# A change to a kernel

A Trainium2 kernel in Tile for eight cores. Each change is traced through the code before it is run; then its result is given, and at the end why.

## The inputs

From the reference program:

~~~python
kernel_name = 'mk_flamingo_gated_d1_seqx_r4_610644'
~~~

The reference program's inputs, by name, type and shape, before any split over the cores:

~~~text
x: bfloat16 [1, 2048, 256]
ctx_1024: bfloat16 [1, 1601, 256]
g_xattn: bfloat16 [1]
g_ffn: bfloat16 [1]
L0_xattn_Wq: bfloat16 [256, 32]
L0_xattn_bq: bfloat16 [32]
L0_xattn_Wk: bfloat16 [256, 32]
L0_xattn_bk: bfloat16 [32]
L0_xattn_Wv: bfloat16 [256, 32]
L0_xattn_bv: bfloat16 [32]
L0_xattn_Wo: bfloat16 [32, 256]
L0_xattn_bo: bfloat16 [256]
L0_ffn_router_w: bfloat16 [256, 8]
L0_ffn_router_b: bfloat16 [8]
L0_ffn_w1: bfloat16 [8, 256, 1024]
L0_ffn_b1: bfloat16 [8, 1024]
L0_ffn_w2: bfloat16 [8, 1024, 256]
L0_ffn_b2: bfloat16 [8, 256]
~~~

## The kernel

This version passes the check below.

~~~python
import concourse.bass as bass
import concourse.tile as tile
from concourse import mybir
from concourse.dve_ops import TENSOR_ADD_SAT
from concourse.masks import make_identity
from concourse.kernels.custom_comms.mesh import tile_mesh_allgather_device, tile_mesh_alltoall_device
F32 = mybir.dt.float32
BF16 = mybir.dt.bfloat16
ACTF = mybir.ActivationFunctionType
ALU = mybir.AluOpType
AX = mybir.AxisListType
ENG = mybir.EngineType
S = 2048
SK = 1601
D = 256
NT = 13
E = 8
DFF = 1024
TOPK = 512
SCALE = 1.0 / (32.0 ** 0.5)
GROUPS = [list(range(8))]
NPASS = 6
SUM_LO, SUM_HI = 1e-20, 1e20
LOCAL = 577
KW = [128, 128, 128, 128, 128, 65]
CAP = 64
YW = 258
KWJ = [128, 128, 128, 128, 65] + [128] * 8
def input_shard_spec():
    return {"x": (None, ("core_a", "core_b", "hbm"), None)}
def kernel(tc, ins, outs):
    nc = tc.nc
    out = outs[0]
    ins = {k: v[:] for k, v in ins.items()}
    x = ins["x"][0]
    ctx = ins["ctx_1024"][0]
    with tc.sbuf_pool(name="const", bufs=1) as cp, \
            tc.sbuf_pool(name="work", bufs=2) as wp, \
            tc.manual_schedule(engines={ENG.PE, ENG.Activation, ENG.DVE, ENG.SP, ENG.Pool}):
        body(tc, nc, ins, out, x, ctx, cp, wp)
def body(tc, nc, ins, out, x, ctx, cp, wp):
    with tc.psum_pool(name="ps_h", bufs=2) as ps_h, \
            tc.psum_pool(name="ps_o", bufs=1) as ps_o, \
            tc.psum_pool(name="ps_m", bufs=1) as ps_m:
        x_sb = cp.tile([128, 2, D], BF16, name="x_sb")
        c_sb = cp.tile([128, 6, D], BF16, name="c_sb")
        wqkv = cp.tile([128, 3, 2, 32], BF16, name="wqkv")
        brow = cp.tile([1, 2, 32], BF16, name="brow")
        bvb = cp.tile([128, 32], BF16, name="bvb")
        wo = cp.tile([33, D], BF16, name="wo")
        gl = cp.tile([128, 2], BF16, name="gl")
        wr_b = cp.tile([128, 2, E], BF16, name="wr_b")
        rb_b = cp.tile([128, E], BF16, name="rb_b")
        b1n = cp.tile([64, 128], BF16, name="b1n")
        b2 = cp.tile([E, D], BF16, name="b2")
        warm = cp.tile([128, 1], F32, name="warm")
        dummy = cp.tile([128, 512], BF16, name="dummy")
        idb = cp.tile([128, 128], BF16, name="idb")
        mask = cp.tile([128, 8, 128], BF16, name="mask")
        def make_mask(name, off):
            m8 = cp.tile([128, 8], BF16, name=name)
            nc.gpsimd.memset(m8[:], 1.0)
            pat = [[-32, 2], [-4, 4]]
            v = m8[:].rearrange("p (a b) -> p a b", a=2)
            nc.gpsimd.affine_select(out=v, in_=v, pattern=pat, compare_op=ALU.is_ge, fill=0.0, base=-1 - off, channel_multiplier=1)
            pat = [[32, 2], [4, 4]]
            nc.gpsimd.affine_select(out=v, in_=v, pattern=pat, compare_op=ALU.is_ge, fill=0.0, base=4 + off, channel_multiplier=-1)
            return m8
        make_identity(nc, idb[:])
        m8 = make_mask("m8", 0)
        nc.gpsimd.dma_start(out=brow[:, 0], in_=ins["L0_xattn_bq"].unsqueeze(0))
        nc.gpsimd.dma_start(out=brow[:, 1], in_=ins["L0_xattn_bk"].unsqueeze(0))
        nc.vector.memset(warm[:], 0.0)
        nc.vector.memset(dummy[:], 0.0)
        wqa = cp.tile([128, 2, 2, 4, 32], BF16, name="wqa")
        nc.vector.memset(wqa[:], 0.0)
        rows = cp.tile([128, 2, 4, 32], BF16, name="rows")
        nc.vector.memset(rows[:], 0.0)
        nc.vector.memset(rows[0:1, 1, :, 0:1], 1.0)
        qpad = cp.tile([128, 4, 32], BF16, name="qpad")
        nc.vector.memset(qpad[:], 0.0)
        ones = cp.tile([128, 128], BF16, name="ones")
        nc.vector.memset(ones[:], 1.0)
        vas = [cp.tile([128, n, 8, 5], BF16, name=f"va{i}") for i, n in enumerate((4, 1))]
        for v in vas:
            nc.vector.memset(v[:], 1.0)
        kvo = cp.tile([128, 168], BF16, name="kvo")
        nc.vector.memset(kvo[:, 128:168], 1.0)
        kvg = cp.tile([128, 8, 168], BF16, name="kvg")
        ev = cp.tile([128, 8, 2], F32, name="ev")
        tha = cp.tile([128, 8, 2], F32, name="tha")
        ya = cp.tile([128, 8, YW], BF16, name="ya")
        yc = cp.tile([128, 8, D], BF16, name="yc")
        opened = tc.collective(replica_groups=GROUPS, shared_outs=[kvg[:], ev[:], tha[:], ya[:], yc[:]], sems=6)
        cc = opened.__enter__()
        def gather(i, dst, src, pattern):
            cc.remote_dma_broadcast_einops(dst, src, remote_sem=cc.sems[i], repeat=pattern)
            cc.wait_inc(cc.sems[i], 16, acquire=[dst])
        nc.scalar.dma_start(out=wqkv[:, 0], in_=ins["L0_xattn_Wq"].rearrange("(k p) c -> p k c", p=128))
        nc.scalar.dma_start(out=wqkv[:, 1], in_=ins["L0_xattn_Wk"].rearrange("(k p) c -> p k c", p=128))
        nc.scalar.activation(warm[:], warm[:], ACTF.Exp)
        nc.sync.dma_start(out=x_sb[:, 0], in_=x[0:128])
        nc.sync.dma_start(out=c_sb[:, 0:2], in_=ctx[0:256].rearrange("(t p) d -> p t d", p=128))
        nc.sync.dma_start(out=c_sb[:, 2:4], in_=ctx[256:512].rearrange("(t p) d -> p t d", p=128))
        nc.scalar.dma_start(out=wqkv[:, 2], in_=ins["L0_xattn_Wv"].rearrange("(k p) c -> p k c", p=128))
        nc.scalar.dma_start(out=bvb[:], in_=ins["L0_xattn_bv"].partition_broadcast(128))
        pid = nc.sync.partition_id()
        nc.sync.dma_start(out=c_sb[:, 4], in_=ctx[bass.ds(pid * 128 + LOCAL, 128)])
        nc.sync.dma_start(out=c_sb[0:65, 5], in_=ctx[512:LOCAL])
        nc.sync.dma_start(out=x_sb[:, 1], in_=x[128:256])
        w1 = [cp.tile([128, 2, DFF], BF16, name=f"w1_{e}") for e in range(E)]
        w2 = [cp.tile([128, 8, D], BF16, name=f"w2_{e}") for e in range(E)]
        def load_w1(e):
            nc.sync.dma_start(out=w1[e][:], in_=ins["L0_ffn_w1"][e].rearrange("(k p) f -> p k f", p=128))
        nc.sync.dma_start(out=b1n[:], in_=ins["L0_ffn_b1"].rearrange("e (f p) -> (e f) p", p=128))
        nc.sync.dma_start(out=wo[0:32], in_=ins["L0_xattn_Wo"])
        nc.sync.dma_start(out=wo[32:33], in_=ins["L0_xattn_bo"].unsqueeze(0))
        nc.sync.dma_start(out=gl[:, 0:1], in_=ins["g_xattn"].partition_broadcast(128))
        nc.sync.dma_start(out=gl[:, 1:2], in_=ins["g_ffn"].partition_broadcast(128))
        nc.sync.dma_start(out=wr_b[:], in_=ins["L0_ffn_router_w"].rearrange("(k p) e -> p k e", p=128))
        nc.sync.dma_start(out=rb_b[:], in_=ins["L0_ffn_router_b"].partition_broadcast(128))
        nc.sync.dma_start(out=b2[:], in_=ins["L0_ffn_b2"])
        def load_weights():
            for e in range(E):
                load_w1(e)
            for e in range(E):
                nc.sync.dma_start(out=w2[e][:], in_=ins["L0_ffn_w2"][e].rearrange("(f p) d -> p f d", p=128))
        nc.vector.tensor_copy(mask[:], m8[:].unsqueeze(2).to_broadcast([128, 8, 128]))
        mhalf = cp.tile([128, 1], F32, name="mhalf")
        nc.gpsimd.memset(mhalf[:], -0.5)
        idf = cp.tile([128, 128], F32, name="idf")
        dsel = cp.tile([128, 16], BF16, name="dsel")
        dth = cp.tile([128, 16], F32, name="dth")
        thm = cp.tile([128, 1], F32, name="thm")
        dc = cp.tile([128, NPASS], F32, name="dc")
        thr = cp.tile([128, NPASS + 1], F32, name="thr")
        io16 = cp.tile([128, 16], F32, name="io16")
        mean_w = cp.tile([128, 128], BF16, name="mean_w")
        ots = [cp.tile([33, 128], BF16, name=f"ot{t}") for t in range(2)]
        cu = cp.tile([128, NPASS, 17], F32, name="cu")
        io64 = cp.tile([128, CAP], BF16, name="io64")
        tri = cp.tile([128, 128], BF16, name="tri")
        yg = cp.tile([128, YW], BF16, name="yg")
        def late_constants():
            make_identity(nc, idf[:])
            nc.gpsimd.iota(io16[:], [[1, 16]], base=1, channel_multiplier=0, allow_small_or_imprecise_dtypes=True)
            nc.gpsimd.memset(mean_w[:], 1.0 / D)
            for t in range(2):
                nc.gpsimd.memset(ots[t][32:33], 1.0)
        def gate_constants():
            for i in range(NPASS):
                nc.gpsimd.memset(cu[:, i], 17.0 ** -(i + 1))
            nc.gpsimd.iota(io64[:], [[1, CAP]], base=1, channel_multiplier=0, allow_small_or_imprecise_dtypes=True)
            nc.gpsimd.memset(tri[:], 1.0)
            nc.gpsimd.affine_select(out=tri[:], in_=tri[:], pattern=[[1, 128]], compare_op=ALU.is_ge, fill=0.0, base=0, channel_multiplier=-1)
            nc.gpsimd.memset(yg[:, D:YW], 0.0)
        def search_constants():
            with nc.allow_low_precision("0 and 1"):
                nc.vector.tensor_reduce(dsel[:], idb[:].rearrange("p (r n) -> p n r", n=16), AX.X, ALU.add)
            nc.vector.tensor_tensor(dth[:], dsel[:], io16[:], ALU.mult)
            nc.vector.tensor_reduce(thm[:], dth[:], AX.X, ALU.add)
            for i in range(NPASS):
                d = (17.0 ** -(i + 2) if i + 1 < NPASS else 0.0) - 17.0 ** -(i + 1)
                nc.vector.tensor_scalar(dc[:, i:i + 1], thm[:], d, None, ALU.mult)
            nc.vector.tensor_scalar(thr[:, 0:1], thm[:], 1.0 / 17.0, None, ALU.mult)
        def stats(src, between=None):
            st = wp.tile([128, 6], F32, name="st", tag="st")
            mv = wp.tile([128, 2], F32, name="mv", tag="mv")
            nc.vector.bn_stats(st[:], src)
            nc.vector.bn_aggr(mv[:], st[:])
            if between is not None:
                between()
            rs = wp.tile([128, 1], F32, name="rs", tag="rs")
            ve = wp.tile([128, 1], F32, name="ve", tag="ve")
            nc.vector.tensor_scalar(ve[:], mv[:, 1:2], 1e-5, None, ALU.add)
            nc.gpsimd.tensor_tensor(rs[:], ve[:], mhalf[:], ALU.pow)
            return mv, rs
        cols = cp.tile([128, 2], F32, name="cols")
        xnt = cp.tile([128, 2, 2, 128], BF16, name="xnt")
        qbd = [cp.tile([128, 8, 128], BF16, name=f"qbd{t}") for t in range(2)]
        def qnorm(t):
            mv, rs = stats(x_sb[:, t])
            xn = wp.tile([128, D], BF16, name="xn", tag="xn")
            nc.vector.tensor_scalar(xn[:], x_sb[:, t], mv[:, 0:1], rs[:, 0:1], ALU.subtract, ALU.mult)
            return xn
        def qtr(t, xn):
            pxt = ps_m.tile([128, 2, 128], BF16, name="pxt", tag="m")
            for k in range(2):
                nc.tensor.transpose(pxt[:, k], xn[:, k * 128:(k + 1) * 128], idb[:])
            nc.vector.tensor_copy(xnt[:, t], pxt[:])
        def qproj(t):
            pq = ps_m.tile([128, 128], F32, name="pq", tag="m")
            for k in range(2):
                nc.tensor.matmul(pq[:], lhsT=wqa[:, 0, k].rearrange("p g r -> p (g r)"), rhs=xnt[:, t, k], start=k == 0, stop=k == 1)
            qt = wp.tile([128, 128], BF16, name="qt", tag="qt")
            nc.vector.tensor_scalar(qt[:], pq[:], cols[:, 0:1], None, ALU.add)
            qheads(t, qt)
        def qheads(t, qt):
            for a in range(2):
                hs = slice(4 * a, 4 * a + 4)
                nc.vector.tensor_tensor(qbd[t][:, hs], qt[:].unsqueeze(1).to_broadcast([128, 4, 128]), mask[:, hs], ALU.mult)
            if t == 1:
                m2 = make_mask("m2", 64)
                nc.gpsimd.tensor_tensor(m2[:], m2[:], m8[:], ALU.add)
                nc.gpsimd.tensor_tensor(qrow[:], qt[:].unsqueeze(1).to_broadcast([128, 8, 128]), m2[:].unsqueeze(2).to_broadcast([128, 8, 128]), ALU.mult)
        qrow = cp.tile([128, 8, 128], BF16, name="qrow")
        ct = [cp.tile([128, 6, 128], BF16, name=f"ct{k}") for k in range(2)]
        kts = [cp.tile([128, n], BF16, name=f"kt{i}") for i, n in enumerate((256, 256, 65))]
        ctf = [c[:].rearrange("p t q -> p (t q)") for c in ct]
        def kv_tr(js, act=False, pair=None):
            n = len(js)
            w = sum(KW[j] for j in js)
            o = js[0] * 128
            ptrs = [ps_h.tile([128, n * 128], BF16, name="ptr", tag="h") if pair is None else pair[:, k] for k in range(2)]
            for k in range(2):
                for i, j in enumerate(js):
                    nc.tensor.transpose(ptrs[k][:, i * 128:i * 128 + KW[j]], c_sb[0:KW[j], j, k * 128:(k + 1) * 128], idb[0:KW[j], 0:KW[j]])
            for k in range(2):
                ptr = ptrs[k]
                if act and k == 1:
                    nc.scalar.copy(ctf[1][:, o:o + w], ptr[:, 0:w])
                else:
                    nc.vector.tensor_copy(ctf[k][:, o:o + w], ptr[:, 0:w])
        def kv_k(pool, tag, js, dst, act=False):
            w = sum(KW[j] for j in js)
            o = js[0] * 128
            pk = pool.tile([128, w], F32, name="pk", tag=tag)
            for k in range(2):
                nc.tensor.matmul(pk[:], lhsT=wqa[:, 1, k].rearrange("p g r -> p (g r)"), rhs=ctf[k][:, o:o + w], start=k == 0, stop=k == 1)
            if act:
                nc.scalar.activation(dst, pk[:], ACTF.Identity, bias=cols[:, 1:2])
                yield
            c = 0
            for d in dst:
                n = d.shape[-1]
                nc.vector.tensor_scalar(d, pk[:, c:c + n], cols[:, 1:2], None, ALU.add)
                c += n
                yield
        def kv_v(pool, tag, js, dst):
            n = len(js)
            w = KW[js[0]]
            pv = pool.tile([128, n, 32], F32, name="pv", tag=tag)
            for i, j in enumerate(js):
                for k in range(2):
                    nc.tensor.matmul(pv[0:w, i], lhsT=ct[k][:, j, 0:w], rhs=wqkv[:, 2, k], start=k == 0, stop=k == 1)
            nc.vector.tensor_tensor(
                dst, pv[0:w, 0:n].rearrange("p t (h d) -> p t h d", h=8),
                bvb[0:w].rearrange("p (h d) -> p h d", h=8).unsqueeze(1).to_broadcast([w, n, 8, 4]), ALU.add)
        def ktile(j):
            return kts[j // 2][:, j % 2 * 128:j % 2 * 128 + KWJ[j]] if j < 5 else kvg[:, j - 5, 0:128]
        def vtile(j, h):
            return vas[j // 4][0:KWJ[j], j % 4, h] if j < 5 else kvg[:, j - 5, 128 + 5 * h:133 + 5 * h]
        x1 = cp.tile([128, 2, D], F32, name="x1")
        xbs = [cp.tile([128, D], BF16, name=f"xb{t}") for t in range(2)]
        p_all = cp.tile([128, 2, E], F32, name="p_all")
        xtb = cp.tile([128, 2, 2, 128], BF16, name="xtb")
        tg = cp.tile([128, 2], F32, name="tg")
        wr = cp.tile([128, 2, E], F32, name="wr")
        rb = cp.tile([128, E], F32, name="rb")
        b1c = cp.tile([128, 64], F32, name="b1c")
        def scores(ps_s, t, j, mid=None):
            w = KWJ[j]
            s = ps_s.tile([128, 2, 512], F32, name="s", tag="s")
            for half in range(2):
                if half and mid is not None:
                    next(mid)
                nc.tensor.matmul(s[0:w, half], lhsT=ktile(j),
                                 rhs=qbd[t][:, 4 * half:4 * half + 4].rearrange("p h q -> p (h q)"), start=True, stop=True)
            return expo(s, w)
        def expo(s, w):
            ex = wp.tile([128, 8, 128], BF16, name="ex", tag="ex", bufs=4)
            nc.scalar.activation(ex[0:w].rearrange("p h q -> p (h q)"), s[0:w].rearrange("p a b -> p (a b)"), ACTF.Exp, scale=SCALE)
            return ex
        def scores_pair(ps_s, js):
            ss = [ps_s.tile([128, 2, 512], F32, name="s", tag="s") for _ in js]
            for i, j in enumerate(js):
                for half in range(2):
                    g = 64 * i + 32 * half
                    nc.tensor.matmul(ss[i][:, half], lhsT=ktile(j)[g:g + 32],
                                     rhs=qrow[g:g + 32, 4 * half:4 * half + 4].rearrange("p h q -> p (h q)"), start=True, stop=True)
            return [expo(s, 128) for s in ss]
        def av(o, ex, j, first, last):
            w = KWJ[j]
            for h in range(8):
                nc.tensor.matmul(o[:, h], lhsT=ex[0:w, h], rhs=vtile(j, h), start=first and h == 0,
                                 stop=last and h == 7, skip_group_check=True)
        okc = cp.tile([128, 2], F32, name="okc")
        oks = cp.tile([128, 2, 8], F32, name="oks")
        okb = cp.tile([128, 1], BF16, name="okb")
        flag = cp.tile([1, 1], mybir.dt.int32, name="flag")
        def okay_sums(t, o):
            nc.vector.tensor_scalar(oks[:, t], sums[:, t], SUM_LO, None, ALU.is_ge)
            nc.vector.scalar_tensor_tensor(oks[:, t], sums[:, t], SUM_HI, oks[:, t], ALU.is_le, ALU.mult, accum_out=okc[:, t:t + 1])
        def true_max(t):
            negm = wp.tile([128, 8], F32, name="negm", tag="negm")
            part = wp.tile([128, 4], F32, name="part", tag="part")
            for h in range(8):
                for c, keys in enumerate((kts[0][:], kts[1][:], kts[2][:], kvg[:, 0:4, 0:128], kvg[:, 4:8, 0:128])):
                    pm = ps_h.tile([128, 512], F32, name="pm", tag="h")
                    w = keys.free_size()
                    nc.tensor.matmul(pm[:, 0:w], lhsT=qbd[t][:, h], rhs=keys, start=True, stop=True)
                    d = negm[:, h:h + 1] if c == 0 else part[:, c - 1:c]
                    nc.vector.tensor_reduce(d, pm[:, 0:w], AX.X, ALU.max)
                for c in range(4):
                    nc.vector.tensor_tensor(negm[:, h:h + 1], negm[:, h:h + 1], part[:, c:c + 1], ALU.max)
            nc.vector.tensor_scalar(negm[:], negm[:], -1.0, None, ALU.mult)
            hilo = wp.tile([128, 8, 33], BF16, name="hilo", tag="hilo")
            nc.vector.memset(hilo[:], 0.0)
            nc.vector.tensor_copy(hilo[:, :, 0], negm[:])
            nc.vector.tensor_tensor(hilo[:, :, 32], negm[:], hilo[:, :, 0], ALU.subtract)
            for a in range(2):
                pr = ps_m.tile([33, 4, 128], F32, name="pr", tag="m")
                for i in range(4):
                    nc.tensor.matmul(pr[:, i], lhsT=hilo[:, 4 * a + i], rhs=idb[:], start=True, stop=True)
                d = qbd[t][0:33, 4 * a:4 * a + 4]
                nc.vector.tensor_tensor(d, d, pr[:], ALU.add)
        sums = cp.tile([128, 2, 8], F32, name="sums")
        mine = cp.tile([128, 2], F32, name="mine")
        def post(t, o, full=False):
            r = wp.tile([128, 8], F32, name="r", tag="r")
            nc.vector.tensor_copy(sums[:, t], o[:, :, 4])
            nc.vector.reciprocal(r[:], sums[:, t])
            on = wp.tile([128, 8, 4], BF16, name="on", tag="on")
            nc.vector.tensor_tensor(on[:], o[:, :, 0:4], r[:].unsqueeze(2).to_broadcast([128, 8, 4]), ALU.mult)
            yield
            pt = ps_m.tile([32, 128], BF16, name="pt", tag="m")
            nc.tensor.transpose(pt[:], on[:].rearrange("p h d -> p (h d)"), idb[:])
            nc.vector.tensor_copy(ots[t][0:32], pt[:])
            yield
            pp = ps_m.tile([128, D], F32, name="pp", tag="m")
            nc.tensor.matmul(pp[:], lhsT=ots[t][:], rhs=wo[:], start=True, stop=True)
            nc.vector.scalar_tensor_tensor(x1[:, t], pp[:], tg[:, 0:1], x_sb[:, t], ALU.mult, ALU.add)
            mv, rs = stats(x1[:, t])
            yield
            px = ps_m.tile([128, 2, 128], F32, name="px", tag="m")
            for k in range(2):
                nc.tensor.transpose(px[:, k], x1[:, t, k * 128:(k + 1) * 128], idf[:])
            xtf = wp.tile([128, 2, 128], F32, name="xtf", tag="xtf")
            nc.vector.tensor_copy(xtf[:], px[:])
            xb = xbs[t]
            nc.vector.tensor_scalar(xb[:], x1[:, t], mv[:, 0:1], rs[:, 0:1], ALU.subtract, ALU.mult)
            yield
            pl = ps_m.tile([128, E], F32, name="pl", tag="m")
            for k in range(2):
                nc.tensor.matmul(pl[:], lhsT=xtf[:, k], rhs=wr[:, k], start=k == 0, stop=k == 1)
            if t == 0:
                yield
            if t == 0 or full:
                pxb = ps_h.tile([128, 2, 128], BF16, name="pxb", tag="h")
                for k in range(2):
                    nc.tensor.transpose(pxb[:, k], xb[:, k * 128:(k + 1) * 128], idb[:])
                nc.vector.tensor_copy(xtb[:, t], pxb[:])
            if t == 0:
                yield
            lg = wp.tile([128, E], F32, name="lg", tag="lg")
            nc.vector.scalar_tensor_tensor(lg[:], pl[:], rs[:, 0:1], rb[:], ALU.mult, ALU.add)
            nm = wp.tile([128, 1], F32, name="nm", tag="nm")
            nc.vector.tensor_reduce(nm[:], lg[:], AX.X, ALU.max, negate=True)
            ss = wp.tile([128, 1], F32, name="ss", tag="ss")
            nc.scalar.activation(lg[:], lg[:], ACTF.Exp, bias=nm[:], accum_out=ss[:])
            rr = wp.tile([128, 1], F32, name="rr", tag="rr")
            nc.vector.reciprocal(rr[:], ss[:])
            nc.vector.tensor_scalar(p_all[:, t], lg[:], rr[:], None, ALU.mult)
        h1 = {}
        todo1 = [(0, g) for g in range(16)]
        cnt = [0]
        def bank(name):
            cnt[0] += 1
            if ps_y is None:
                return (ps_m if cnt[0] % 3 == 0 else ps_h).tile([128, 512], F32, name=name, tag="m" if cnt[0] % 3 == 0 else "h")
            if cnt[0] % 2:
                return ps_h.tile([128, 512], F32, name=name, tag="h")
            return ps_y.tile([128, 512], F32, name=name, tag="y")
        ps_y = None
        def mm1(eng, hbank=False, ph=None):
            if not todo1:
                return
            t, g = todo1.pop(0)
            e, fq = divmod(g, 2)
            if fq == 0:
                h1[t, e] = cp.tile([128, 8, 128], BF16, name=f"h1_{t}_{e}")
            if ph is None:
                ph = ps_h.tile([128, 512], F32, name="ph", tag="h") if hbank else bank("ph")
            mm1_group(t, g, eng, ph)
        def mm1_group(t, g, eng, ph):
            e, fq = divmod(g, 2)
            ht = h1[t, e]
            ph = ph[:].rearrange("p (a b) -> p a b", a=4)
            for i in range(4):
                f = fq * 4 + i
                for k in range(2):
                    nc.tensor.matmul(ph[:, i], lhsT=w1[e][:, k, f * 128:(f + 1) * 128], rhs=xtb[:, t, k], start=k == 0, stop=k == 1)
            b = b1c[:, g * 4:g * 4 + 4]
            if eng[0] == "v":
                nc.vector.custom_op(TENSOR_ADD_SAT, out=ht[:, fq * 4:fq * 4 + 4], in0=ph,
                                    in1=b[:].unsqueeze(2).to_broadcast([128, 4, 128]), s0=float("inf"), s1=0.0)
            else:
                for i in range(4):
                    nc.scalar.activation(ht[:, fq * 4 + i], ph[:, i], ACTF.Relu, bias=b[:, i:i + 1])
        def wcopy(i, copy=nc.vector.tensor_copy):
            for k in range(2):
                copy(wqa[:, i, k, :, 1:17].rearrange("p (a h) c -> p a h c", a=2),
                                      wqkv[:, i, k].rearrange("p (h c) -> p h c", h=2).unsqueeze(1).to_broadcast([128, 2, 2, 16]))
        def brows(i):
            nc.vector.tensor_copy(rows[0:1, i, :, 1:17].rearrange("o (a h) c -> o a h c", a=2), brow[:, i].rearrange("o (h c) -> o h c", h=2).unsqueeze(1).to_broadcast([1, 2, 2, 16]))
        with tc.psum_pool(name="ps_s", bufs=2) as ps_s:
            pd = ps_m.tile([128, 512], F32, name="pd", tag="m")
            def spin(p, n, w=512):
                for i in range(n):
                    nc.tensor.matmul(p[:, 0:w], lhsT=dummy[:, 0:128], rhs=dummy[:, 0:w], start=True, stop=True)
            spin(pd, 4)
            pxr = ps_s.tile([128, 2, 128], BF16, name="pxr", tag="s")
            for k in range(2):
                nc.tensor.transpose(pxr[:, k], x_sb[:, 0, k * 128:(k + 1) * 128], idb[:])
            xrt = cp.tile([128, 2, 128], BF16, name="xrt")
            mv, rs = stats(x_sb[:, 0], lambda: nc.vector.tensor_copy(xrt[:], pxr[:]))
            spin(pd, 1)
            pw = ps_o.tile([128, 32], F32, name="pw", tag="o")
            for k in range(2):
                nc.tensor.matmul(pw[:], lhsT=ones[:], rhs=wqkv[:, 0, k], start=k == 0, stop=k == 1)
            csb = cp.tile([128, 32], F32, name="csb")
            nc.scalar.copy(csb[:], pw[:])
            pqn = ps_m.tile([128, 32], F32, name="pqn", tag="m")
            for k in range(2):
                nc.tensor.matmul(pqn[:], lhsT=xrt[:, k], rhs=wqkv[:, 0, k], start=k == 0, stop=k == 1)
            brows(0)
            qu = cp.tile([128, 32], F32, name="qu")
            nc.vector.scalar_tensor_tensor(qu[:], csb[:], mv[:, 0:1], pqn[:], ALU.mult, ALU.subtract)
            wcopy(1, nc.scalar.copy)
            nc.vector.tensor_scalar(qpad[:, 0:2, 1:17], qu[:].rearrange("p (h c) -> p h c", h=2), rs[:, 0:1], None, ALU.mult)
            brows(1)
            kv_tr([0, 1], act=True)
            pcol = ps_o.tile([128, 2], F32, name="pcol", tag="o")
            def bcol(c):
                nc.tensor.matmul(pcol[:, c:c + 1], lhsT=rows[:, c].rearrange("o g r -> o (g r)"), rhs=ones[:, 0:1], start=True, stop=True)
                return lambda: nc.vector.tensor_copy(cols[:, c:c + 1], pcol[:, c:c + 1])
            bcol(0)()
            pd2 = ps_s.tile([128, 512], F32, name="pd2", tag="s")
            spin(pd2, 1, 320)
            pq = ps_m.tile([128, 128], BF16, name="pq", tag="m")
            nc.tensor.transpose(pq[:], qpad[:].rearrange("p g r -> p (g r)"), idb[:])
            qt = wp.tile([128, 128], BF16, name="qt", tag="qt")
            nc.vector.tensor_scalar(qt[:], pq[:], -1.0, cols[:, 0:1], ALU.mult, ALU.add)
            def k0(j):
                pk = ps_s.tile([128, 128], F32, name="pk", tag="s")
                for k in range(2):
                    nc.tensor.matmul(pk[:], lhsT=wqa[:, 1, k].rearrange("p g r -> p (g r)"), rhs=ct[k][:, j], start=k == 0, stop=k == 1)
                return lambda: nc.scalar.activation(kts[0][:, j * 128:(j + 1) * 128], pk[:], ACTF.Identity, bias=cols[:, 1:2])
            bcol(1)()
            ka = k0(0)
            kb = k0(1)
            qheads(0, qt)
            ka()
            kb()
            kv_tr([2, 3], act=True)
            seq = [(0, j) for j in range(NT)] + [(1, j) for j in (4, 0, 1, 2, 3, 5, 6, 7, 8, 9, 10, 11, 12)]
            sh = [ps_m.tile([128, 512], F32, name="sa", tag="m"), ps_s.tile([128, 512], F32, name="sb", tag="s")]
            ex0 = wp.tile([128, 8, 128], BF16, name="ex", tag="ex", bufs=4)
            for a in range(2):
                nc.tensor.matmul(sh[a][:], lhsT=ktile(0), rhs=qbd[0][:, 4 * a:4 * a + 4].rearrange("p h q -> p (h q)"), start=True, stop=True)
                nc.scalar.activation(ex0[:, 4 * a:4 * a + 4].rearrange("p h q -> p (h q)"), sh[a][:], ACTF.Exp, scale=SCALE)
            pto = ps_o.tile([128, 2, 256], BF16, name="pto", tag="o")
            kv_tr([4, 5], pair=pto)
            next(kv_k(ps_h, "h", [2, 3], [kts[1][:]]))
            exs = {0: ex0, 1: scores(ps_s, 0, 1)}
            k45 = kv_k(ps_h, "h", [4, 5], [kvo[:, 0:128], kts[2][:]])
            next(k45)
            exs[2] = scores(ps_s, 0, 2)
            kv_v(ps_o, "o", [4], kvo[:, 128:168].rearrange("p (t h d) -> p t h d", t=1, h=8)[:, :, :, 0:4])
            gather(0, kvg[:], kvo[:], "R p f -> S p R f")
            nc.vector.memset(w1[0][:, 0, 0:1], 0.0)
            load_weights()
            kv_v(ps_m, "m", [0, 1, 2, 3], vas[0][:, :, :, 0:4])
            next(k45)
            wcopy(0)
            late_constants()
            o = {}
            gen = None
            for n, (t, j) in enumerate(seq):
                first, last = n % NT == 0, n % NT == NT - 1
                if first:
                    o[t] = ps_o.tile([128, 8, 5], F32, name="o", tag="o")
                if n == 12:
                    av(o[t], exs.pop(n), j, first, last)
                    gen = post(0, o[0])
                    next(gen)
                if n == 0:
                    exs[3] = scores(ps_s, *seq[3])
                if 1 < n <= 15:
                    exs[n + 2] = scores(ps_s, *seq[n + 2], mid=gen if n >= 13 else None)
                if n == 16:
                    next(gen)
                if n in (17, 19, 21, 23):
                    exs[n + 1], exs[n + 2] = scores_pair(ps_s, [seq[n + 1][1], seq[n + 2][1]])
                if n <= 17 and n != 12:
                    av(o[t], exs.pop(n), j, first, last)
                if n in (19, 21, 23, 25):
                    for i in (n - 1, n):
                        av(o[t], exs.pop(i), seq[i][1], False, i == 25)
                if n == 2:
                    kv_v(ps_m, "m", [5], vas[1][0:65, :, :, 0:4])
                    xn1 = qnorm(1)
                if n == 5:
                    qtr(1, xn1)
                if n == 6:
                    qproj(1)
                if n == 7:
                    nc.vector.tensor_copy(wr[:], wr_b[:])
                    nc.vector.tensor_copy(rb[:], rb_b[:])
                    search_constants()
                if n == 8:
                    gate_constants()
                    pcs = ps_m.tile([128, E], F32, name="pcs", tag="m")
                    for k in range(2):
                        nc.tensor.matmul(pcs[:], lhsT=mean_w[:], rhs=wr_b[:, k], start=k == 0, stop=k == 1)
                    nc.vector.tensor_tensor(wr[:], wr[:], pcs[:].unsqueeze(1).to_broadcast([128, 2, E]), ALU.subtract)
                if n == 10:
                    pb1 = ps_m.tile([128, 64], BF16, name="pb1", tag="m")
                    nc.tensor.transpose(pb1[:], b1n[:], idb[0:64, 0:64])
                    nc.vector.tensor_copy(b1c[:], pb1[:])
                if n == 10:
                    nc.scalar.activation(tg[:], gl[:], ACTF.Tanh)
                if n in (12, 17):
                    next(gen, None)
                if n == 16:
                    okay_sums(0, o[0])
                if n == 25:
                    gen = post(1, o[1])
                    next(gen)
                if n >= 16 and n != 24:
                    mm1("v" if n < 24 else "a", hbank=n >= 24)
                if n in (19, 21, 23):
                    mm1("v")
        def spread(ev):
            evr = wp.tile([128, 2, 8, 16], F32, name="evr", tag="evr", bufs=1)
            nc.vector.tensor_copy(evr[:], ev[:].rearrange("p r t -> p t r").unsqueeze(3).to_broadcast([128, 2, 8, 16]))
            pvl = ps_m.tile([128, 2, 128], F32, name="pvl", tag="m")
            for t in range(2):
                nc.tensor.transpose(pvl[:, t], evr[:, t].rearrange("p r n -> p (r n)"), idf[:])
            return pvl
        def count(pvl, i):
            cm = wp.tile([128, 256], BF16, name="cm", tag="cm")
            cn = wp.tile([128, 1], BF16, name="cn", tag="cn")
            with nc.allow_low_precision("counts up to 256 are exact in bf16"):
                nc.vector.tensor_scalar(cm[:], pvl[:].rearrange("p a b -> p (a b)"), thr[:, i:i + 1], None, ALU.is_ge, ALU.add, accum_out=cn[:])
            nc.vector.tensor_tensor(cu[:, i, 16:17], thr[:, i:i + 1], dc[:, i:i + 1], ALU.add)
            return cn
        def narrow(pc, cn, i):
            nc.tensor.matmul(pc[:, 0:16], lhsT=cn[:].to_broadcast([128, 128]), rhs=dsel[:], start=True, stop=True)
            ok = wp.tile([128, 17], F32, name="ok", tag="ok")
            nxt = thr[:, i + 1:i + 2] if i < NPASS - 1 else mine[:, 0:1]
            nc.vector.scalar_tensor_tensor(ok[:], pc[:], float(TOPK) - 0.5, cu[:, i], ALU.is_ge, ALU.mult, accum_out=nxt)
        def counters():
            pc = ps_o.tile([128, 17], F32, name="pc", tag="o")
            nc.vector.memset(pc[:, 16:17], float(S))
            return pc
        gtb = cp.tile([128, 2, E], BF16, name="gtb")
        gtt = cp.tile([E, 2, 128], BF16, name="gtt")
        okm = cp.tile([1, 1], F32, name="okm")
        mk = cp.tile([128, 2, E], BF16, name="mk")
        def gate_mask(tha):
            nc.vector.tensor_tensor(mk[:], p_all[:], tha[:, :, 0:1].rearrange("p a b -> p (b a)").unsqueeze(1).to_broadcast([128, 2, E]), ALU.is_ge)
        def gate_values():
            nc.vector.scalar_tensor_tensor(gt[:], mk[:], tg[:, 1:2], p_all[:], ALU.mult, ALU.mult)
            nc.vector.tensor_copy(gtb[:], gt[:])
        def gate_rows(pool, tag, copy):
            pg = pool.tile([E, 2, 128], BF16, name="pg", tag=tag)
            for t in range(2):
                nc.tensor.transpose(pg[:, t], gtb[:, t], idb[:])
            copy(gtt[:], pg[:])
        gt = cp.tile([128, 2, E], F32, name="gt")
        y = cp.tile([128, 2, D], BF16, name="y")
        ov = out[0].rearrange("(r t p) d -> t p r d", p=128, t=2)
        def redo():
            for t in range(2):
                true_max(t)
                o2 = ps_o.tile([128, 8, 5], F32, name="o2", tag="o")
                for j in range(NT):
                    w = KWJ[j]
                    ex = wp.tile([128, 8, 128], BF16, name="ex", tag="ex", bufs=4)
                    for a in range(2):
                        sh = ps_h.tile([128, 512], F32, name="sh", tag="h")
                        nc.tensor.matmul(sh[0:w], lhsT=ktile(j), rhs=qbd[t][:, 4 * a:4 * a + 4].rearrange("p h q -> p (h q)"), start=True, stop=True)
                        nc.scalar.activation(ex[0:w, 4 * a:4 * a + 4].rearrange("p h q -> p (h q)"), sh[0:w], ACTF.Exp, scale=SCALE)
                    av(o2, ex, j, j == 0, j == NT - 1)
                for _ in post(t, o2, full=True):
                    pass
            for e in range(E):
                h1[1, e] = cp.tile([128, 8, 128], BF16, name=f"h1_1_{e}")
            for t in range(2):
                for g in range(16):
                    mm1_group(t, g, "a", ps_h.tile([128, 512], F32, name="ph", tag="h"))
            ev2 = cp.tile([128, 8, 2], F32, name="ev2")
            tile_mesh_alltoall_device(tc, ev2[:], p_all[:], "R p t S -> S p R t", replica_groups=GROUPS)
            pvl = spread(ev2)
            pc = counters()
            for i in range(NPASS):
                narrow(pc, count(pvl, i), i)
            tha2 = cp.tile([128, 8, 2], F32, name="tha2")
            tile_mesh_allgather_device(tc, tha2[:], mine[:], "R p f -> S p R f", replica_groups=GROUPS)
            gate_mask(tha2)
            gate_values()
            gate_rows(ps_m, "m", nc.vector.tensor_copy)
            pb = ps_m.tile([128, 2, D], F32, name="pb", tag="m")
            for t in range(2):
                nc.tensor.matmul(pb[:, t], lhsT=gtt[:, t], rhs=b2[:], start=True, stop=True)
            nc.vector.tensor_tensor(x1[:], x1[:], pb[:], ALU.add)
            for t in range(2):
                for e in range(E):
                    py = ps_h.tile([128, 512], F32, name="py", tag="h")
                    for f in range(8):
                        nc.tensor.matmul(py[:, 0:D], lhsT=h1[t, e][:, f], rhs=w2[e][:, f], start=f == 0, stop=f == 7)
                    dst = y[:, t] if e == E - 1 else x1[:, t]
                    nc.vector.scalar_tensor_tensor(dst, py[:, 0:D], gt[:, t, e:e + 1], x1[:, t], ALU.mult, ALU.add)
                yr = cp.tile([128, 8, D], BF16, name=f"yr{t}")
                tile_mesh_allgather_device(tc, yr[:], y[:, t], "R p d -> S p R d", replica_groups=GROUPS)
                nc.sync.dma_start(out=ov[t], in_=yr[:])
        with tc.psum_pool(name="ps_y", bufs=4, reuse_waits="tile") as ps_y:
            def mm2(t, e):
                py = ps_y.tile([128, 2, D], F32, name="py", tag="y")
                for i in range(2):
                    for f in range(8):
                        nc.tensor.matmul(py[:, i], lhsT=h1[t, e + i][:, f], rhs=w2[e + i][:, f], start=f == 0, stop=f == 7)
                        if i == 1 and f == 7:
                            nc.scalar.copy(eoa[:, e:e + 2], py[:])
                        if f % 4 == 3:
                            yield
            eoa = cp.tile([128, E, D], BF16, name="eoa")
            def quanta():
                for e in (0, 2, 4, 6):
                    yield from mm2(0, e)
            work2 = quanta()
            turn = [0]
            def fill():
                turn[0] ^= 1
                if turn[0] and todo1:
                    mm1("a", hbank=True)
                else:
                    next(work2, None)
            for k in range(5):
                if k:
                    next(gen, None)
                for _ in range((0, 0, 2, 1, 1)[k]):
                    fill()
            cc.remote_dma_broadcast_einops(ev[:], p_all[:], remote_sem=cc.sems[1], rearrange="R p t S -> S p R t")
            cc.wait_inc(cc.sems[1], 16, acquire=[ev[:]])
            okay_sums(1, o[1])
            nc.vector.tensor_tensor(okb[:], okc[:, 0:1], okc[:, 1:2], ALU.add)
            for _ in range(3):
                fill()
            pvl = spread(ev)
            pc = counters()
            for i in range(NPASS):
                cn = count(pvl, i)
                fill()
                if i == NPASS - 1:
                    pf = ps_m.tile([128, 1], F32, name="pf", tag="m")
                    nc.tensor.matmul(pf[:], lhsT=ones[:], rhs=okb[:], start=True, stop=True)
                    nc.vector.tensor_copy(mine[:, 1:2], pf[:])
                narrow(pc, cn, i)
                if i < 5:
                    fill()
            gather(2, tha[:], mine[:], "R p f -> S p R f")
            while todo1:
                mm1("a", hbank=True)
            for _ in work2:
                pass
            gate_mask(tha)
            pn = ps_m.tile([128, 2, E], F32, name="pn", tag="m")
            nc.tensor.matmul(pn[:, 0], lhsT=tri[:], rhs=mk[:, 1], start=True, stop=True)
            nc.tensor.matmul(pn[:, 1], lhsT=ones[:], rhs=mk[:, 1], start=True, stop=True)
            gate_values()
            gate_rows(ps_h, "h", nc.scalar.copy)
            pb = ps_y.tile([128, D], F32, name="pb", tag="y")
            pcb = ps_y.tile([128, D], F32, name="pcb", tag="y")
            slot = cp.tile([128, E], F32, name="slot")
            nc.vector.tensor_tensor(slot[:], pn[:, 0], mk[:, 1], ALU.mult)
            sel = cp.tile([128, E, CAP], BF16, name="sel")
            selg = cp.tile([128, E, CAP], BF16, name="selg")
            sgt = cp.tile([128, 4, 128], BF16, name="sgt")
            xtc = cp.tile([128, 2, E, CAP], BF16, name="xtc")
            eo = cp.tile([128, 4, D], BF16, name="eo")
            h1c = [cp.tile([128, 8, CAP], BF16, name=f"h1c{e}") for e in range(E)]
            groups = (0, 1), (1, 4), (4, 8)
            yb = [cp.tile([128, 128], BF16, name=f"yb{c}") for c in range(2)]
            acc = cp.tile([128, 4, D], F32, name="acc")
            def gate_a(e):
                nc.vector.scalar_tensor_tensor(x1[:, 0], eoa[:, e], gt[:, 0, e:e + 1], x1[:, 0], ALU.mult, ALU.add)
            nc.gpsimd.tensor_tensor(acc[:], eoa[:, 4:8], gt[:, 0, 4:8].unsqueeze(2).to_broadcast([128, 4, D]), ALU.mult)
            for e in range(E):
                nc.vector.tensor_scalar(sel[:, e], io64[:], slot[:, e:e + 1], None, ALU.is_equal)
                if e == 1:
                    nc.vector.tensor_reduce(yg[:, D:D + 1], pn[:, 1], AX.X, ALU.max)
            def pack(gi):
                e0, e1 = groups[gi]
                px = (ps_o if gi % 2 == 0 else ps_m).tile([128, 512], F32, name="pxc", tag="om"[gi % 2])
                n = (e1 - e0) * CAP
                pxs = [px[:, 0:n], px[:, 256:256 + n]]
                for k in range(2):
                    nc.tensor.matmul(pxs[k], lhsT=xbs[1][:, k * 128:(k + 1) * 128],
                                     rhs=sel[:, e0:e1].rearrange("p a b -> p (a b)"), start=True, stop=True)
                for k in range(2):
                    nc.scalar.copy(xtc[:, k, e0:e1].rearrange("p a b -> p (a b)"), pxs[k])
            pack(0)
            nc.tensor.matmul(pb[:], lhsT=gtt[:, 0], rhs=b2[:], start=True, stop=True)
            nc.tensor.matmul(pcb[:], lhsT=gtt[:, 1], rhs=b2[:], start=True, stop=False, skip_group_check=True)
            pack(1)
            nc.gpsimd.tensor_tensor(selg[:], sel[:], gtb[:, 1].unsqueeze(2).to_broadcast([128, E, CAP]), ALU.mult)
            nc.gpsimd.tensor_tensor(acc[:, 0:2], acc[:, 0:2], acc[:, 2:4], ALU.add)
            nc.gpsimd.tensor_tensor(acc[:, 0], acc[:, 0], acc[:, 1], ALU.add)
            def up(e):
                pool, tag = {2: (ps_m, "m"), 3: (ps_o, "o"), 6: (ps_y, "y"), 7: (ps_y, "y")}.get(e, (ps_h, "h"))
                ph = pool.tile([128, 8, CAP], F32, name="phc", tag=tag)
                for f in range(8):
                    for k in range(2):
                        nc.tensor.matmul(ph[:, f], lhsT=w1[e][:, k, f * 128:(f + 1) * 128], rhs=xtc[:, k, e], start=k == 0, stop=k == 1)
                b = b1c[:, e * 8:e * 8 + 8]
                if e in (3, 6):
                    for f in range(8):
                        nc.scalar.activation(h1c[e][:, f], ph[:, f], ACTF.Relu, bias=b[:, f:f + 1])
                    return
                nc.vector.custom_op(TENSOR_ADD_SAT, out=h1c[e][:], in0=ph[:], in1=b.unsqueeze(2).to_broadcast([128, 8, CAP]), s0=float("inf"), s1=0.0)
            def down(p, pool, tag, cols=((0, D),)):
                for c0, c1 in cols:
                    py = pool.tile([128, 512], F32, name="pyc", tag=tag)
                    for f in range(8):
                        for i in range(2):
                            nc.tensor.matmul(py[64 * i:64 * i + 64, c0:c1], lhsT=h1c[2 * p + i][:, f], rhs=w2[2 * p + i][:, f, c0:c1],
                                             start=f == 0, stop=f == 7, skip_group_check=True)
                    nc.scalar.copy(eo[:, p, c0:c1], py[:, c0:c1])
                    yield
            for e in range(2):
                gate_a(e)
            up(0)
            pack(2)
            up(1)
            for e in range(2, 4):
                gate_a(e)
            up(2)
            nc.vector.tensor_tensor(x1[:, 0], x1[:, 0], pb[:], ALU.add)
            nc.vector.tensor_tensor(yg[:, 0:D], x1[:, 0], acc[:, 0], ALU.add)
            gather(3, ya[:], yg[:], "R p d -> S p R d")
            nc.sync.dma_start(out=ov[0], in_=ya[:, :, 0:D])
            for e in range(3, 8):
                up(e)
            pst = ps_m.tile([128, 4, 128], BF16, name="pst", tag="m")
            for p in range(4):
                nc.tensor.transpose(pst[:, p], selg[:, 2 * p:2 * p + 2].rearrange("p a b -> p (a b)"), idb[:])
            nc.vector.tensor_copy(sgt[:], pst[:])
            next(down(0, ps_o, "o"))
            next(down(1, ps_h, "h"))
            next(down(2, ps_h, "h"))
            c2 = ((0, 128), (128, 256))
            for _ in down(3, ps_y, "y", c2):
                pass
            for p in range(3):
                nc.tensor.matmul(pcb[:], lhsT=sgt[:, p], rhs=eo[:, p], start=False, stop=False, skip_group_check=True)
            for i, (c0, c1) in enumerate(c2):
                nc.tensor.matmul(pcb[:, c0:c1], lhsT=sgt[:, 3], rhs=eo[:, 3, c0:c1], start=False, stop=True, skip_group_check=True)
                nc.vector.tensor_tensor(yb[i][:], x1[:, 1, c0:c1], pcb[:, c0:c1], ALU.add)
                gather(4 + i, yc[:, :, c0:c1], yb[i][:], "R p d -> S p R d")
            nc.vector.tensor_reduce(okm[:], tha[0:1, :, 1], AX.X, ALU.min)
            over = cp.tile([1, 1], F32, name="over")
            nc.vector.tensor_reduce(over[:], ya[0:1, :, D], AX.X, ALU.max)
            nc.vector.scalar_tensor_tensor(flag[:], over[:], CAP + 0.5, okm[:], ALU.is_le, ALU.mult)
            opened.__exit__(None, None, None)
            okay = nc.values_load(flag[:], min_val=0, max_val=2048)
            nc.sync.dma_start(out=ov[1], in_=yc[:])
            with tc.If(okay != 2048, preferred_fallthrough_block=False):
                redo()
~~~

## The check

Each version is built for the chip and then run in the instruction-level simulator with its race detector on. The run must end, and the outputs must be finite and agree with the reference within bounds. A version can fail by a data race, a semaphore race, a deadlock, NaN or inf, wrong values, a read of memory that it has not written, or a refusal by the build. The simulator fills memory that was never written with NaN and refuses most reads of bytes that still belong to an earlier tile. Tile gives a tile its slot at its first write; tiles of one tag take their slots in the order in which the code first writes them, while other ready work may be reordered; a deadlock over slots is found when the kernel is built.

## Change 1, to the kernel above

~~~diff
--- before.py
+++ after.py
@@ -658,18 +658,17 @@
                     nc.tensor.matmul(pf[:], lhsT=ones[:], rhs=okb[:], start=True, stop=True)
                     nc.vector.tensor_copy(mine[:, 1:2], pf[:])
                 narrow(pc, cn, i)
-                if i < 5:
+                if i < 2:
                     fill()
             gather(2, tha[:], mine[:], "R p f -> S p R f")
-            while todo1:
-                mm1("a", hbank=True)
-            for _ in work2:
-                pass
+            assert not todo1
+            fill()
             gate_mask(tha)
             pn = ps_m.tile([128, 2, E], F32, name="pn", tag="m")
             nc.tensor.matmul(pn[:, 0], lhsT=tri[:], rhs=mk[:, 1], start=True, stop=True)
             nc.tensor.matmul(pn[:, 1], lhsT=ones[:], rhs=mk[:, 1], start=True, stop=True)
             gate_values()
+            fill()
             gate_rows(ps_h, "h", nc.scalar.copy)
             pb = ps_y.tile([128, D], F32, name="pb", tag="y")
             pcb = ps_y.tile([128, D], F32, name="pcb", tag="y")
@@ -702,6 +701,8 @@
                 for k in range(2):
                     nc.scalar.copy(xtc[:, k, e0:e1].rearrange("p a b -> p (a b)"), pxs[k])
             pack(0)
+            for _ in work2:
+                pass
             nc.tensor.matmul(pb[:], lhsT=gtt[:, 0], rhs=b2[:], start=True, stop=True)
             nc.tensor.matmul(pcb[:], lhsT=gtt[:, 1], rhs=b2[:], start=True, stop=False, skip_group_check=True)
             pack(1)
~~~

### Trace

1. The diff, hunk by hunk.
   - Hunk 1a: `if i < 5` becomes `if i < 2`, so three `fill()` calls go from the search loop.
   - Hunk 1b: the drain of `todo1` becomes `assert not todo1`, and the drain of `work2` becomes one `fill()`. This touches `h1`, `eoa` and tag "y".
   - Hunk 1c: one `fill()` is added after `gate_values()`.
   - Hunk 2: the drain of `work2` now follows `pack(0)`, ahead of the `pb` matmul. It touches `py` (tag "y") and `eoa`.

2. Does the assert hold? `todo1` starts with 16 groups.
   - The main loop calls `mm1` for n = 16 to 23 and 25 (9 calls), plus n = 19, 21, 23 (3 calls). Four groups remain.
   - Fills before the search: `(0, 0, 2, 1, 1)` gives 4, then `range(3)` gives 3, so 7.
   - `turn[0] ^= 1` makes fills 1, 3, 5, 7 take `mm1` and fills 2, 4, 6 take `next(work2, None)`.
   - After fill 7 `todo1` is empty and `work2` has advanced 3 times. The assert passes.

3. How far does `work2` go? `mm2` yields at `f % 4 == 3` for two values of i, so 4 quanta per call and 16 in all. The copy `nc.scalar.copy(eoa[:, e:e + 2], py[:])` is issued in quanta 4, 8, 12 and 16, before that quantum's yield.
   - Passing code: the search has 6 + 5 = 11 fills, reaching quantum 14, and the old drain issues 15 and 16 before `gate_mask`.
   - Changed code: the search has 6 + 2 = 8 fills, reaching quantum 11.
   - The `fill()` before `gate_mask` is quantum 12, which ends `mm2(0, 4)` and issues the copy into `eoa[:, 4:6]`.
   - The `fill()` after `gate_values()` is quantum 13: the first four f values of e = 6, i = 0. No copy is issued.
   - Quanta 14, 15, 16 come only in the new drain after `pack(0)`. The copy into `eoa[:, 6:8]` is in quantum 16.

4. Can the "y" slots deadlock? One `py` is [128, 2, 256] F32, 2 KiB, one bank, and `bufs=4`. The four `py` tiles take the slots in order e = 0, 2, 4, 6. `py` for e = 6 is first written in quantum 13. `pb` and `pcb` are first written after the drain, and need the slots of e = 0 and e = 2, whose copies were issued in quanta 4 and 8. No wait points forward, so this closes at those copies.

5. Do the other pools stall? `pn` sits in `ps_m`, `pg` in `ps_h`, and `pack(0)` uses `ps_o`. `pxc` follows `pc`, whose last reader is `narrow`, already issued. The PE work in quanta 13 to 16 needs `h1[0, 6]`, `h1[0, 7]` and `w2`. Their groups 12 to 15 of `todo1` were issued by fill 7. No cycle arises.

6. Who reads `eoa`, and after which writes?
   - `gate_a(e)` reads `eoa[:, e]` for e = 0 to 3, written in quanta 4 and 8. This is closed.
   - The line `nc.gpsimd.tensor_tensor(acc[:], eoa[:, 4:8], gt[:, 0, 4:8]...)` reads experts 4 to 7. It stands between `def gate_a` and the `sel` loop, above `def pack` and `pack(0)`.
   - At that point only quantum 13 has been issued. `eoa[:, 4:6]` is written; `eoa[:, 6:8]` is not.

7. Could dependency tracking still put the copy ahead of the read? Tile derives RAW and WAR from the traced access history. The read is traced first, so the later copy into `eoa[:, 6:8]` gains a WAR edge and waits for the Pool read. The order is therefore fixed the wrong way round and is not a race.

8. What are those bytes? `eoa` is its own tile in `cp`, with `bufs=1`. The printed writers of `eoa` are only the four copies. Columns 6 and 7 hold 2 × 256 bf16 values per partition with no earlier writer, so they are never-written memory, filled with NaN. The multiply would carry NaN to `acc[:, 2:4]`, then by the adds into `acc[:, 0]`, and by `nc.vector.tensor_tensor(yg[:, 0:D], x1[:, 0], acc[:, 0], ALU.add)` into the gathered output rows.

9. Remaining place: moving the drain ahead of `pb` leaves the `pcb` accumulation alone, because `py`, `pb` and `pcb` hold separate banks while alive. `gt` and `gtb` are written by `gate_values()` before their reads. Nothing else is found.

10. Forecast: the counts leave one certain fault on every schedule. The Pool multiply reads `eoa[:, 6:8]` before its only write is issued. A NaN in `acc` and the output is the consequence of that read, so the unwritten read should be met first. Slots and the assert hold.

Verdict before the run: it reads memory that it has not written, or goes out of bounds (chance of passing: 3 in 100).

### Result

The version read memory that it had not written, or went out of bounds.

~~~text
concourse.bass_interp.WorkerFailure: Worker process crashed during simulation: 1 (exit code 1), 2 (exit code 1), 3 (exit code 1), 4 (exit code 1), 5 (exit code 1), 6 (exit code 1), 7 (exit code 1), 8 (exit code 1)
Worker 1 raised RuntimeError: Attempt to read data for sbuf tensor eoa_963 (id: 156) accessed memory that's partially uninitialized
(The other workers' errors are in this exception's `raised`, and on stderr.)
~~~

## Trying a fix

Step 6 found it: worker 1's `eoa_963` is `eoa`, "partially uninitialized" because the Pool multiply precedes the copy into `eoa[:, 6:8]`. The repair tried here puts that multiply after the moved drain. Moving the read, rather than restoring the old drain, keeps the change's deferral.

~~~diff
--- before.py
+++ after.py
@@ -686,5 +686,4 @@
             def gate_a(e):
                 nc.vector.scalar_tensor_tensor(x1[:, 0], eoa[:, e], gt[:, 0, e:e + 1], x1[:, 0], ALU.mult, ALU.add)
-            nc.gpsimd.tensor_tensor(acc[:], eoa[:, 4:8], gt[:, 0, 4:8].unsqueeze(2).to_broadcast([128, 4, D]), ALU.mult)
             for e in range(E):
                 nc.vector.tensor_scalar(sel[:, e], io64[:], slot[:, e:e + 1], None, ALU.is_equal)
@@ -704,4 +703,5 @@
             for _ in work2:
                 pass
+            nc.gpsimd.tensor_tensor(acc[:], eoa[:, 4:8], gt[:, 0, 4:8].unsqueeze(2).to_broadcast([128, 4, D]), ALU.mult)
             nc.tensor.matmul(pb[:], lhsT=gtt[:, 0], rhs=b2[:], start=True, stop=True)
             nc.tensor.matmul(pcb[:], lhsT=gtt[:, 1], rhs=b2[:], start=True, stop=False, skip_group_check=True)
~~~

All four copies into `eoa` now precede the multiply, so it takes read-after-write waits on the two whose data it reads, into `eoa[:, 4:6]` and `eoa[:, 6:8]`. It still precedes both Pool adds on `acc` and the read into `yg`. No tile or slot is added: `py` for e = 6 takes the fourth "y" slot, while `pb` and `pcb` reuse those of e = 0 and 2. The small risk left is a second fault that the worker crash hid. Chance of passing: 93 in 100.

The patched version passed the check.

The pass confirms that issuing the multiply after the drain removes the fault, with change 1's later fills and later drain kept; the patched version was not run on a chip. It is a cure: the read now waits for the copies that write its data. Splitting the multiply, with only `eoa[:, 6:8]` after the drain, should also serve, but was not run.

## Why change 1 failed

Tile orders a read only after writes traced before it; a copy traced later can only wait for that read. Before the change, `for _ in work2:` ahead of `gate_mask(tha)` issued the last copy above the multiply, so the multiply waited for it.

The fault is there on a chip too (not run): the multiply would take whatever bytes SBUF held there, and `acc` carries them into `yg` and the gathered output.

The trace in hindsight. The forecast was right. Step 6 decided it, resting on step 3's count; recounted, 3 + 6 + 2 + 1 + 1 = 13 quanta before the Pool read holds, as do the 12 groups taken in the main loop and the four taken by fills. The result settles that the WAR direction in step 7 does not rescue the read, and that the assert and the slots of tag "y" did not stop the build first. The trace named no second fault, and the patched version showed none. In the passing kernel the fills issued the first three copies, and the drain issued the fourth, all before the same Pool line. No step rested on left-out lines.

To carry over. When a change delays the drain of a generator that issues writes, count which writes have been issued at each reader in code order, including readers placed between function definitions. Dependency tracking orders a read only after writes traced before it.
